# A change to a kernel

A Trainium2 kernel in raw Bass. Each change is traced through the code before it is run; then its result is given, and at the end why.

## The inputs

From the reference program:

~~~python
kernel_name = 'mk_seq_preln_d1_jaxref_r2_b5c8cb'
~~~

The reference program's inputs, by name, type and shape:

~~~text
L0_attn_x: float32 [4, 2048, 512]
L0_attn_conv_w: float32 [512, 1, 4]
L0_attn_conv_b: float32 [512]
L0_attn_Win: float32 [512, 80]
L0_attn_b_in: float32 [80]
L0_attn_Wout: float32 [16, 512]
L0_attn_b_out: float32 [512]
L0_attn_A_log: float32 [16]
L0_ffn_w_router: float32 [512, 64]
L0_ffn_b_router: float32 [64]
L0_ffn_we_gate: float32 [64, 512, 256]
L0_ffn_we_up: float32 [64, 512, 256]
L0_ffn_we_down: float32 [64, 256, 512]
L0_ffn_ws_gate: float32 [512, 256]
L0_ffn_ws_up: float32 [512, 256]
L0_ffn_ws_down: float32 [256, 512]
~~~

## The kernel

This version passes the check below. Parts that the changes do not touch are left out, as marked.

~~~python
from contextlib import ExitStack
import concourse.bass as bass
from concourse import mybir
ALU = mybir.AluOpType
ACT = mybir.ActivationFunctionType
AX = mybir.AxisListType
F32 = mybir.dt.float32
F32R = mybir.dt.float32r
BF16 = mybir.dt.bfloat16
I32 = mybir.dt.int32
U32 = mybir.dt.uint32
P = 128
B, L, D = 4, 2048, 512
T = B * L
DC = D // P
N_STATE, TAPS = 16, 4
PROJ = 3 * N_STATE
E, F, TOPK = 64, 256, 8
FC = F // P
GROUPS, TOP_GROUPS = 8, 4
GSIZE = E // GROUPS
ROUTED_SCALE = 2.5
LN_EPS = 1e-5
A_EPS = 1e-4
ROW = D + E
NB = T // P
TILES = T * TOPK // P + E
TABLE = (TILES // P + 1) * P
SUB = 4
WSLOTS = 4
UNROLL, SHORT = 8, 4
NEG = -3.0e38
class Shared:
    pass
def after(eng, sem, count):
    if not isinstance(count, int) or count > 0:
        eng.wait_ge(sem, count)
# ... lines 38 to 42 left out
def constants(nc, k):
    with ExitStack() as ctx:
        ahead_i = ctx.enter_context(nc.sbuf_tensor("ahead_i", [NB, NB], I32))
        ahead = ctx.enter_context(nc.sbuf_tensor("ahead", [NB, NB], F32))
        left_i = ctx.enter_context(nc.sbuf_tensor("left_i", [NB, P], I32))
        row_i = ctx.enter_context(nc.sbuf_tensor("row_i", [P, TABLE], I32))
        rank_i = ctx.enter_context(nc.sbuf_tensor("rank_i", [P, TABLE], I32))
        slot_i = ctx.enter_context(nc.sbuf_tensor("slot_i", [NB, P], I32))
        block_i = ctx.enter_context(nc.sbuf_tensor("block_i", [NB, 1], I32))
        block_f = ctx.enter_context(nc.sbuf_tensor("block_f", [NB, 1], F32))
        in_group = ctx.enter_context(nc.sbuf_tensor("in_group", [NB, 1], F32))
        is_first = ctx.enter_context(nc.sbuf_tensor("is_first", [NB, 1], F32))
        step = ctx.enter_context(nc.sbuf_tensor("step", [NB, 1], F32))
        made = ctx.enter_context(nc.semaphore("consts_made"))
        cleared = ctx.enter_context(nc.semaphore("consts_cleared"))
        dve_made = ctx.enter_context(nc.semaphore("consts_dve_made"))
        R = B * N_STATE
        block = ctx.enter_context(nc.Block())
        @block.gpsimd
        def _(pool):
            nc.gpsimd.memset(k.bias_raw[:], 0.0).then_inc(cleared, 1)
            nc.gpsimd.memset(k.ident[:], 0.0).then_inc(cleared, 1)
            nc.gpsimd.memset(k.tri[:], 1.0).then_inc(cleared, 1)
            nc.gpsimd.memset(k.neg_tri[:], -1.0).then_inc(cleared, 1)
            nc.gpsimd.memset(k.nhalf[:], -0.5)
            nc.gpsimd.memset(k.euler[:], 2.718281828459045)
            nc.gpsimd.iota(ahead_i[:], [[1, NB]], base=0, channel_multiplier=-1).then_inc(made, 1)
            nc.gpsimd.iota(left_i[:], [[0, P]], base=NB, channel_multiplier=-1).then_inc(made, 1)
            nc.gpsimd.iota(slot_i[:], [[1, P]], base=0, channel_multiplier=0).then_inc(made, 1)
            nc.gpsimd.iota(block_i[:], [[0, 1]], base=0, channel_multiplier=1).then_inc(made, 1)
            nc.gpsimd.iota(row_i[:], [[1, TABLE]], base=0, channel_multiplier=0).then_inc(made, 1)
            nc.gpsimd.iota(rank_i[:], [[P, TABLE]], base=0, channel_multiplier=1).then_inc(made, 1)
            nc.gpsimd.iota(k.tile_i[:], [[P, TILES // P + 1]], base=0, channel_multiplier=1).then_inc(made, 1)
            pool.wait_ge(cleared, 4)
            nc.gpsimd.affine_select(out=k.ident[:], in_=k.ident[:], compare_op=ALU.not_equal, fill=1.0,
                                    base=0, pattern=[[-1, P]], channel_multiplier=1).then_inc(made, 1)
            for tri in (k.tri, k.neg_tri):
                nc.gpsimd.affine_select(out=tri[:], in_=tri[:], compare_op=ALU.is_ge, fill=0.0,
                                        base=0, pattern=[[1, P]], channel_multiplier=-1).then_inc(made, 1)
        @block.vector
        def _(dve):
            nc.vector.memset(k.zeros[:], 0.0).then_inc(dve_made, 1)
            nc.vector.memset(k.wout_raw[:], 0.0).then_inc(dve_made, 1)
            nc.vector.memset(k.last_weight[:], 1.0)
            dve.wait_ge(made, 7)
            nc.vector.tensor_scalar(ahead[:], ahead_i[:], 0.0, None, ALU.max)
            nc.vector.tensor_copy(k.left[:], left_i[:])
            nc.vector.tensor_copy(k.slot_row[:], slot_i[:])
            nc.vector.tensor_copy(k.tile_row[:], row_i[:])
            nc.vector.tensor_copy(k.rank_row[:], rank_i[:])
            nc.vector.tensor_copy(k.tile_f[:], k.tile_i[:])
            nc.vector.tensor_copy(block_f[:], block_i[:])
            dve.drain()
            nc.vector.tensor_scalar(k.last_weight[:, P - 1:P], k.rank_row[:, 0:1], 1.0, None, ALU.add)
            nc.vector.tensor_copy(k.ahead[:], ahead[:])
            nc.vector.tensor_scalar(k.is_ahead[:], ahead[:], 1.0, None, ALU.min)
            nc.vector.tensor_scalar(block_i[:], block_i[:], SUB - 1, None, ALU.bitwise_and)
            nc.vector.tensor_scalar(is_first[:], block_f[:], 0.0, float((SUB - 1) * L - P), ALU.is_equal, ALU.mult)
            dve.drain()
            nc.vector.tensor_copy(in_group[:], block_i[:])
            dve.drain()
            nc.vector.tensor_scalar(step[:], in_group[:], 0.0, float(P - SUB * L), ALU.is_equal, ALU.mult)
            dve.drain()
            nc.vector.scalar_tensor_tensor(out=step[:], in0=step[:], scalar=float(L), in1=is_first[:], op0=ALU.add,
                                           op1=ALU.add)
            dve.drain()
            nc.vector.tensor_copy(k.ranks[:, :, P + 1], step[:].to_broadcast([NB, E]))
        @block.sync
        def _(sp):
            sp.wait_ge(dve_made, 1)
            sp.dma_start(k.router_bias[:], k.b_router.partition_broadcast(P)).then_inc(k.wout_loaded, 16)
            sp.dma_start(k.rows[T:T + P, :], k.zeros[:]).then_inc(k.zeros_stored, 16)
            sp.dma_start(k.out[T:T + P, :], k.zeros[:, 0:D]).then_inc(k.zeros_stored, 16)
def ssm_inputs(nc, k):
    QT = 4
    QL = L // QT
    HB = 64
    with ExitStack() as ctx:
        def sb(name, shape, dt=F32):
            return ctx.enter_context(nc.sbuf_tensor(name, shape, dt))
        def ps(name, shape, dt=F32):
            return ctx.enter_context(nc.psum_tensor(name, shape, dt))
        def sem(name):
            return ctx.enter_context(nc.semaphore("a_" + name))
# ... lines 127 to 168 left out
        NT = L // P
        H = L // 2
# ... lines 171 to 211 left out
        def _(pool):
            with pool.Fori(0, B * QT // 2) as n:
                for half in range(2):
                    pool.wait_ge(var_ready, 2 * n + half + 1)
                    nc.gpsimd.tensor_tensor(rstd[:, half], var_eps[:], k.nhalf[:], ALU.pow).then_inc(rstd_ready, 1)
# ... lines 217 to 333 left out
        def _(act):
# ... lines 335 to 340 left out
            act.dma_start(b_pair[N_STATE:PROJ, :], k.b_in[N_STATE:5 * N_STATE].rearrange("(n j) -> n j", j=2)) \
                .then_inc(w_loaded, 16)
            for j, w in enumerate((k.ws_gate, k.ws_up)):
                act.dma_start(k.w_gu[:, j, :, :], w.rearrange("(p c) f -> p c f", c=DC)).then_inc(k.shared_loaded, 16)
            act.dma_start(k.w_down[:], k.ws_down.rearrange("(p c) d -> p c d", c=FC)).then_inc(k.shared_loaded, 16)
# ... lines 346 to 405 left out
def scan_states(nc, k):
    R = B * N_STATE
    H = L // 2
    with ExitStack() as ctx:
        def sb(name, shape, dt=F32):
            return ctx.enter_context(nc.sbuf_tensor("s_" + name, shape, dt))
        def sem(name):
            return ctx.enter_context(nc.semaphore("s_" + name))
# ... lines 414 to 449 left out
        def _(sp):
            for at in range(0, P, N_STATE):
                sp.dma_start(a_log[at:at + N_STATE, :], k.A_log.unsqueeze(1)).then_inc(a_loaded, 16)
            def load(j, half, sem):
                rows = k.proj[half, j].rearrange("b n l -> (b n) l")
                for late in range(2):
                    sp.dma_start(part[R * late:R * late + R, j - 1, half, :],
                                 rows[:, H * late:H * late + H]).then_inc(sem, 16)
            sp.wait_ge(k.last_stored, 16 * 4)
            for j in (1, 2):
                for half in range(2):
                    load(j, half, loaded_bc)
            sp.wait_ge(k.zeros_stored, 32)
        @block.gpsimd
        def _(pool):
            nc.gpsimd.memset(half_col[:], 0.5)
            nc.gpsimd.memset(minus_one[:], -1.0)
            pool.wait_ge(a_loaded, P)
            nc.gpsimd.tensor_tensor(e_a[:], k.euler[:], a_log[:], ALU.pow).then_inc(exp_ready, 1)
            pool.drain()
            nc.gpsimd.memset(k.states[R:P, 1, :].bitcast(F32), 1.0)
            pool.drain()
            pool.wait_ge(w_high_ready, 2)
            nc.gpsimd.tensor_tensor(k.wout_low[0:R], k.wout_raw[0:R], k.wout_high[0:R].bitcast(F32), ALU.subtract)
            pool.drain()
            nc.gpsimd.tensor_tensor(k.wout_low[R + 32:P], k.bias_raw[R + 32:P], k.wout_low[R + 32:P].bitcast(F32),
                                    ALU.subtract)
            pool.drain()
            pool.wait_ge(loaded_bc, 16 * 8)
            for x in range(2):
                nc.gpsimd.tensor_tensor(part[:, x, 0, :], part[:, x, 0, :], part[:, x, 1, :],
                                        ALU.add).then_inc(bc_ready, 1)
        @block.scalar
        def _(act):
            act.wait_ge(delta_ready, 1)
            nc.scalar.activation(t0[:], delta[:], ACT.Abs)
            act.drain()
            nc.scalar.activation(t1[:], t0[:], ACT.Sigmoid).then_inc(act_step, 1)
            act.drain()
            nc.scalar.activation(t2[:], t1[:], ACT.Ln).then_inc(log_ready, 1)
            act.drain()
            nc.scalar.activation(t3[:], t2[:], ACT.Sigmoid).then_inc(log_ready, 1)
            act.wait_ge(k.wout_loaded, 16 * (4 * B + 1))
            nc.scalar.copy(k.wout_high[:], k.wout_raw[:]).then_inc(w_high_ready, 1)
            nc.scalar.copy(k.wout_low[R:P], k.bias_raw[R:P]).then_inc(w_high_ready, 1)
            act.wait_ge(softplus_ready, 1)
            act.wait_ge(small_ready, 2)
            nc.scalar.activation(t1[:], t0[:], ACT.Sigmoid, scale=neg_e_a[:]).then_inc(act_step, 1)
            nc.scalar.activation(t2[:], t0[:], ACT.Identity, scale=sixth[:], bias=half_col[:]).then_inc(affine_ready, 1)
            act.drain()
            nc.scalar.activation(t4[:], t1[:], ACT.Identity, scale=2.0, bias=minus_one[:]).then_inc(affine_ready, 1)
            act.wait_ge(product_ready, 1)
            nc.scalar.activation(t2[:], t2[:], ACT.Identity, scale=is_small[:], bias=is_small[:]).then_inc(affine_ready, 1)
            for late in range(2):
                act.wait_ge(states_made, late + 1)
                for copy in range(2):
                    nc.scalar.copy(k.states[0:R, copy, H * late:H * late + H],
                                   t3[0:R, :] if late == 0 else t0[0:R, :]).then_inc(high_ready, 1)
# ... lines 508 to 514 left out
            nc.vector.tensor_tensor(k.w_down_low[:], k.w_down[:], k.w_down_high[:].bitcast(F32), ALU.subtract)
            v.wait_ge(exp_ready, 1)
            nc.vector.tensor_scalar(is_big[:], e_a[:], A_EPS, None, ALU.is_ge)
            nc.vector.tensor_scalar(is_small[:], e_a[:], A_EPS, None, ALU.is_lt)
            nc.vector.tensor_scalar(neg_e_a[:], e_a[:], -1.0, None, ALU.mult).then_inc(small_ready, 1)
            nc.vector.tensor_scalar(neg_small[:], e_a[:], A_EPS, -1.0, ALU.min, ALU.mult)
            v.drain()
            nc.vector.tensor_tensor(a_safe[:], e_a[:], is_small[:], ALU.max)
            nc.vector.tensor_scalar(sixth[:], neg_small[:], 1.0 / 6.0, None, ALU.mult).then_inc(small_ready, 1)
            v.drain()
            nc.vector.reciprocal(scale_big[:], a_safe[:])
            v.drain()
            nc.vector.tensor_scalar(scale_big[:], scale_big[:], is_big[:], -1.0, ALU.mult, ALU.mult)
            v.wait_ge(log_ready, 2)
            nc.vector.reciprocal(t4[:], t3[:])
            v.drain()
            nc.vector.scalar_tensor_tensor(out=t4[:], in0=t4[:], scalar=-1.0, in1=t1[:], op0=ALU.add, op1=ALU.mult)
            v.drain()
            nc.vector.scalar_tensor_tensor(out=t4[:], in0=t4[:], scalar=-1.0, in1=t2[:], op0=ALU.add, op1=ALU.add)
            v.drain()
            nc.vector.scalar_tensor_tensor(out=t0[:], in0=delta[:], scalar=0.0, in1=t4[:], op0=ALU.max,
                                           op1=ALU.subtract).then_inc(softplus_ready, 1)
            v.drain()
            v.wait_ge(act_step, 2)
            nc.vector.tensor_scalar(t3[:], t1[:], -1.0, 1.0, ALU.mult, ALU.add)
            v.drain()
            nc.vector.reciprocal(t3[:], t3[:])
            v.wait_ge(affine_ready, 1)
            nc.vector.scalar_tensor_tensor(out=t2[:], in0=t2[:], scalar=neg_small[:], in1=t0[:], op0=ALU.mult,
                                           op1=ALU.mult).then_inc(product_ready, 1)
            v.drain()
            v.wait_ge(affine_ready, 2)
            nc.vector.tensor_tensor(t1[:], t1[:], t3[:], ALU.mult)
            nc.vector.scalar_tensor_tensor(out=t4[:], in0=t4[:], scalar=scale_big[:], in1=t3[:], op0=ALU.mult,
                                           op1=ALU.mult)
            v.drain()
            v.wait_ge(affine_ready, 3)
            nc.vector.tensor_tensor(t4[:], t4[:], t2[:], ALU.add)
            v.drain()
            v.wait_ge(bc_ready, 2)
            nc.vector.tensor_tensor(t4[:], t4[:], bm, ALU.mult)
            v.drain()
            nc.vector.tensor_tensor_scan(t2[0:R, :], t1[0:R, :], t4[0:R, :], 0.0, ALU.mult, ALU.add)
            v.drain()
            nc.vector.tensor_copy(carry[R:P, :], t2[0:R, H - 1:H])
            nc.vector.tensor_tensor(t3[0:R, :], cm[0:R], t2[0:R, :], ALU.mult).then_inc(states_made, 1)
            v.drain()
            nc.vector.tensor_tensor_scan(t2[R:P, :], t1[R:P, :], t4[R:P, :], carry[R:P, :], ALU.mult, ALU.add)
            v.drain()
            nc.vector.tensor_tensor(t0[0:R, :], cm[R:P], t2[R:P, :], ALU.mult).then_inc(states_made, 1)
            v.drain()
            for late in range(2):
                cols = slice(H * late, H * late + H)
                v.wait_ge(high_ready, 2 * late + 1)
                nc.vector.tensor_tensor(k.states[R:P, 0, cols], t3[0:R, :] if late == 0 else t0[0:R, :],
                                        k.states[0:R, 0, cols].bitcast(F32), ALU.subtract)
def token_tiles(nc, k):
    G = L // P
    with ExitStack() as ctx:
        def sb(name, shape, dt=F32):
            return ctx.enter_context(nc.sbuf_tensor("t_" + name, shape, dt))
        def ps(name, shape, dt=F32):
            return ctx.enter_context(nc.psum_tensor("t_" + name, shape, dt))
        def sem(name):
            return ctx.enter_context(nc.semaphore("t_" + name))
        x_in = sb("x_in", [P, SUB, D])
        chs = sb("chs", [P, 2, 2, P], F32R)
        x1 = sb("x1", [P, 2, SUB, D])
        stats = sb("stats", [P, SUB, 6])
        moments = sb("moments", [P, SUB, 2])
        var_eps = sb("var_eps", [P, SUB])
        rstd = sb("rstd", [P, SUB])
        shift = sb("shift", [P, SUB])
        xn = sb("xn", [P, 2, SUB, D])
        xT = sb("xT", [P, 2, DC, P])
        xT_high = sb("xT_high", [P, 2, DC, P], F32R)
        xT_low = sb("xT_low", [P, 2, DC, P], F32R)
        sig = sb("sig", [P, 2, F])
        silu = sb("silu", [P, 2, F])
        h = sb("h", [P, 2, F])
        hT_high = sb("hT_high", [P, 2, FC, P], F32R)
        hT_low = sb("hT_low", [P, 2, FC, P], F32R)
        y_out = sb("y_out", [P, SUB, D])
        scores = sb("scores", [P, 2, SUB, E])
        biased = sb("biased", [P, SUB, E])
        hi4 = sb("hi4", [P, SUB, GROUPS, 4])
        lo4 = sb("lo4", [P, SUB, GROUPS, 4])
        hi2 = sb("hi2", [P, SUB, GROUPS, 2])
        mid2 = sb("mid2", [P, SUB, GROUPS, 2])
        lo2 = sb("lo2", [P, SUB, GROUPS, 2])
        hi1 = sb("hi1", [P, SUB, GROUPS])
        mid1 = sb("mid1", [P, SUB, GROUPS])
        lo1 = sb("lo1", [P, SUB, GROUPS])
        gscore = sb("gscore", [P, SUB, GROUPS])
        gsorted = sb("gsorted", [P, SUB, GROUPS])
        g_above = sb("g_above", [P, SUB, GROUPS])
        g_tied = sb("g_tied", [P, SUB, GROUPS])
        n_above = sb("n_above", [P, SUB])
        ones8 = sb("ones8", [P, GROUPS])
        g_rank = sb("g_rank", [P, SUB, GROUPS])
        g_open = sb("g_open", [P, SUB, GROUPS])
        masked = sb("masked", [P, SUB, E])
        top = sb("top", [P, SUB, TOPK])
        struck = sb("struck", [P, SUB, E])
        chosen = sb("chosen", [P, 2, SUB, E], BF16)
        picked = sb("picked", [P, SUB, E])
        partial = sb("partial", [P, SUB, E // 2])
        total = sb("total", [P, SUB])
        inverse = sb("inverse", [P, SUB])
        weights = sb("weights", [P, SUB, E])
        counts = sb("counts", [E, 2, SUB, P], BF16)
        ps_y = ps("ps_y", [P, D])
        ps_x = ps("ps_x", [P, DC, P])
        ps_r = ps("ps_r", [P, SUB, E])
        ps_h = ps("ps_h", [P, FC, P])
        ps_gu = [ps(f"ps_gu{i}", [P, 2, F]) for i in range(2)]
        ps_o = ps("ps_o", [P, D])
        ps_count = ps("ps_count", [E, SUB, P])
        first_y = (ps_y[:], ps_o[:], ps_gu[0][:].rearrange("p j f -> p (j f)"), ps_gu[1][:].rearrange("p j f -> p (j f)"))
        x_loaded = [sem(f"x_loaded{i}") for i in range(SUB)]
        chs_ready = sem("chs_ready")
        y_done = sem("y_done")
        x1_made = sem("x1_made")
        var_ready = sem("var_ready")
        rstd_ready = sem("rstd_ready")
        shift_ready = sem("shift_ready")
        normed = sem("normed")
        xn_stored = [sem(f"xn_stored{i}") for i in range(2)]
        xt_done = sem("xt_done")
        xT_ready = sem("xT_ready")
        xT_high_ready = sem("xT_high_ready")
        xT_low_ready = sem("xT_low_ready")
        r_done = sem("r_done")
        scored = sem("scored")
        gu_done = sem("gu_done")
        sig_ready = sem("sig_ready")
        h_made = sem("h_made")
        ht_done = sem("ht_done")
        hT_high_ready = sem("hT_high_ready")
        hT_low_ready = sem("hT_low_ready")
        o_done = sem("o_done")
        out_made = sem("out_made")
        out_stored = [sem(f"out_stored{i}") for i in range(SUB)]
        chosen_ready = sem("chosen_ready")
        weights_ready = sem("weights_ready")
        weights_stored = sem("weights_stored")
        counted = sem("counted")
        counts_kept = sem("counts_kept")
        counts_stored = [sem(f"counts_stored{i}") for i in range(2)]
        ranks_loaded = sem("ranks_loaded")
        block = ctx.enter_context(nc.Block())
        rows = k.rows[0:T, :].rearrange("(b j p) d -> b j p d", j=G, p=P)
        out = k.out[0:T, :].rearrange("(b j p) d -> b j p d", j=G, p=P)
        def walk(eng, step):
            def pair(n, first, last):
                for half in range(2):
                    g = 2 * n + half
                    behind = half if first else 2
                    ahead = 1 - half if last else 2
                    for s in range(SUB):
                        step(g, half, s, behind, ahead)
            pair(0, True, False)
            pair(1, False, False)
            with eng.Fori(2, G // 2 - 1) as n:
                pair(n, False, False)
            pair(G // 2 - 1, False, True)
        @block.sync
        def _(sp):
            def load_x(g, s):
                sp.wait_ge(x1_made, SUB * g + s + 1)
                sp.dma_start(x_in[:, s, :], k.x_blocks[s, g]).then_inc(x_loaded[s], 16)
            def store_xn(g, half, s):
                sp.wait_ge(normed, SUB * g + s + 1)
                sp.dma_start(rows[s, g, :, 0:D], xn[:, half, s, :]).then_inc(xn_stored[half], 16)
            def store_weights(g):
                sp.wait_ge(weights_ready, g + 1)
                for s in range(SUB):
                    sp.dma_start(rows[s, g, :, D:ROW], weights[:, s, :]).then_inc(weights_stored, 16)
            def store_counts(g, half):
                sp.wait_ge(counts_kept, g + 1)
                sp.dma_start(k.counts[bass.ds(SUB * g, SUB)].rearrange("s e t -> e s t"), counts[:, half]) \
                    .then_inc(counts_stored[half], 16)
            def load_ranks(at, to):
                sp.dma_start(k.ranks[at:to, :, 0:P], k.counts[at:to]).then_inc(ranks_loaded, 16)
            def store_out(g, s):
                sp.wait_ge(out_made, SUB * g + s + 2)
                sp.dma_start(out[s, g], y_out[:, s, :]).then_inc(out_stored[s], 16)
            def step(g, half, s, behind, ahead):
                if ahead >= 2:
                    load_x(g + 2, s)
                if ahead >= 1 and s >= 2:
                    for t in (2 * s - 4, 2 * s - 3):
                        store_xn(g + 1, 1 - half, t)
                if s >= 2:
                    store_out(g, s - 2)
                elif behind >= 1:
                    store_out(g - 1, s + 2)
                if s == 0 and behind >= 2:
                    store_weights(g - 2)
                if s == 2 and behind >= 2:
                    store_counts(g - 2, half)
            for g in range(2):
                for s in range(SUB):
                    load_x(g, s)
            for s in range(SUB):
                store_xn(0, 0, s)
            walk(sp, step)
            for s in (SUB - 2, SUB - 1):
                store_out(G - 1, s)
            for half in range(2):
                sp.wait_ge(counts_stored[half], 16 * (G // 2 - 1))
            load_ranks(0, SUB * (G - 2))
            for half, g in enumerate((G - 2, G - 1)):
                store_counts(g, half)
            for half in range(2):
                sp.wait_ge(counts_stored[half], 16 * G // 2)
            load_ranks(SUB * (G - 2), NB)
            for g in (G - 2, G - 1):
                store_weights(g)
            for s in range(SUB):
                sp.wait_ge(out_stored[s], 16 * G)
            for half in range(2):
                sp.wait_ge(xn_stored[half], 16 * SUB * G // 2)
            sp.wait_ge(weights_stored, 16 * SUB * G)
            sp.wait_ge(ranks_loaded, 32)
        @block.gpsimd
        def _(pool):
            def deviation(g):
                pool.wait_ge(var_ready, g + 1)
                after(pool, normed, SUB * g)
                nc.gpsimd.tensor_tensor(rstd[:], var_eps[:], k.nhalf[:], ALU.pow).then_inc(rstd_ready, 1)
            def weigh(g, half):
                pool.wait_ge(chosen_ready, g + 1)
                after(pool, weights_ready, g)
                nc.gpsimd.tensor_tensor(picked[:], scores[:, half], chosen[:, half], ALU.mult)
                pool.drain()
                nc.gpsimd.tensor_tensor(partial[:], picked[:, :, 0:E // 2], picked[:, :, E // 2:E], ALU.add)
                pool.drain()
                width = E // 4
                while width >= 1:
                    nc.gpsimd.tensor_tensor(partial[:, :, 0:width], partial[:, :, 0:width],
                                            partial[:, :, width:2 * width], ALU.add)
                    pool.drain()
                    width //= 2
                nc.gpsimd.tensor_scalar(total[:], partial[:, :, 0], 1e-20, 1.0 / ROUTED_SCALE, ALU.add, ALU.mult)
                pool.drain()
                nc.gpsimd.tensor_tensor(total[:], total[:], inverse[:], ALU.pow)
                pool.drain()
                after(pool, weights_stored, 16 * SUB * g)
                nc.gpsimd.tensor_tensor(weights[:], picked[:], total[:].unsqueeze(2).to_broadcast([P, SUB, E]),
                                        ALU.mult).then_inc(weights_ready, 1)
            def step(g, half, s, behind, ahead):
                if s == 1 and ahead >= 1:
                    deviation(g + 1)
                if s == SUB - 1 and behind >= 1:
                    weigh(g - 1, 1 - half)
            nc.gpsimd.memset(inverse[:], -1.0)
            pool.drain()
            deviation(0)
            walk(pool, step)
            weigh(G - 1, 1)
        @block.tensor
        def _(pe):
            pe.sem_inc(xt_done, 2 * SUB)
            pe.sem_inc(gu_done, 2)
            pe.sem_inc(ht_done, 2)
            pe.sem_inc(o_done, 2)
            def ssm_out(g, half, s):
                if s == 0:
                    pe.wait_ge(chs_ready, g + 1)
                if isinstance(g, int) and g == 0:
                    bank = first_y[s]
                else:
                    bank = ps_y
                    pe.wait_ge(x1_made, SUB * g + s + SUB)
                nc.tensor.matmul(bank[:], chs[:, half, 0, :], k.wout_high[:, s, :], start=True,
                                 stop=False)
                nc.tensor.matmul(bank[:], chs[:, half, 1, :], k.wout_low[:, s, :], start=False,
                                 stop=True).then_inc(y_done, 1)
            def turn_x(g, half, s):
                i = SUB * g + s
                pe.wait_ge(normed, i + 1)
                pe.wait_ge(xT_low_ready, i + 1)
                chunks = xn[:, half, s, :].rearrange("p (q c) -> p c q", c=DC)
                for c in range(DC):
                    last = nc.tensor.transpose(ps_x[:, c, :], chunks[:, c, :], k.ident[:])
                last.then_inc(xt_done, 1)
            def gate_up(g, s, turned):
                i = SUB * g + s
                pe.wait_ge(xT_high_ready, i + 2)
                pe.wait_ge(h_made, i + 1)
                for j, (x, w) in enumerate(((xT_high, k.w_gu_high), (xT_high, k.w_gu_low), (xT_low, k.w_gu_high))):
                    if x is xT_low:
                        if turned:
                            turn_h(*turned)
                        pe.wait_ge(xT_low_ready, i + 2)
                    for c in range(DC):
                        last = nc.tensor.matmul(ps_gu[s % 2][:], x[:, s % 2, c, :], w[:, :, c, :],
                                                start=(j == 0 and c == 0), stop=(j == 2 and c == DC - 1))
                last.then_inc(gu_done, 1)
            def route(g, s):
                i = SUB * g + s
                pe.wait_ge(xT_ready, i + 2)
                pe.wait_ge(scored, i + 1)
                for c in range(DC):
                    last = nc.tensor.matmul(ps_r[:, s, :], xT[:, s % 2, c, :],
                                            k.w_r[:, c, :], start=(c == 0), stop=(c == DC - 1))
                last.then_inc(r_done, 1)
            def down(g, s):
                i = SUB * g + s
                pe.wait_ge(hT_high_ready, i + 2)
                pe.wait_ge(out_made, i + 1)
                for j, (x, w) in enumerate(((hT_high, k.w_down_high), (hT_high, k.w_down_low), (hT_low, k.w_down_high))):
                    if x is hT_low:
                        pe.wait_ge(hT_low_ready, i + 2)
# ... lines 830 to 896 left out
            def copy_states(g, half):
                after(act, y_done, SUB * (g - 1))
                nc.scalar.copy(chs[:, half], k.states[:, :, bass.ds(P * g, P)].bitcast(F32)).then_inc(chs_ready, 1)
# ... lines 900 to 966 left out
        def _(v):
# ... lines 968 to 1012 left out
            def finish(g, half, s):
                i = SUB * g + s
                v.wait_ge(o_done, i + 3)
                after(v, out_stored[s], 16 * g)
                nc.vector.tensor_tensor(y_out[:, s, :], x1[:, half, s, :], ps_o[:], ALU.add).then_inc(out_made, 1)
            def group_halves(g, half):
                v.wait_ge(scored, SUB * (g + 1) + SUB)
# ... lines 1020 to 1125 left out
def tile_table(nc, k):
    Q = TILES // P + 1
    with ExitStack() as ctx:
        def sb(name, shape, dt=F32):
            return ctx.enter_context(nc.sbuf_tensor("q_" + name, shape, dt))
# ... lines 1131 to 1136 left out
        this = sb("this", [P, Q])
        before = sb("before", [P, Q])
        expert = sb("expert", [P, Q])
        order = sb("order", [P, Q])
# ... lines 1141 to 1164 left out
        def ps(name, shape):
            return ctx.enter_context(nc.psum_tensor("q_" + name, shape, F32))
# ... lines 1167 to 1172 left out
        made = ctx.enter_context(nc.semaphore("q_made"))
        stored = ctx.enter_context(nc.semaphore("q_stored"))
        pairs_stored = ctx.enter_context(nc.semaphore("q_pairs_stored"))
        totalled = ctx.enter_context(nc.semaphore("q_totalled"))
        upto_made = ctx.enter_context(nc.semaphore("q_upto_made"))
        upto_turned = ctx.enter_context(nc.semaphore("q_upto_turned"))
        of_tile_made = ctx.enter_context(nc.semaphore("q_of_tile_made"))
        begins_made = ctx.enter_context(nc.semaphore("q_begins_made"))
        spread_out = ctx.enter_context(nc.semaphore("q_spread_out"))
        block = ctx.enter_context(nc.Block())
        @block.vector
        def _(v):
# ... lines 1185 to 1211 left out
            nc.vector.scalar_tensor_tensor(out=of_tile[:], in0=this_row[:], scalar=ends[:], in1=of_tile[:],
                                           op0=ALU.is_lt, op1=ALU.mult).then_inc(of_tile_made, 1)
            nc.vector.tensor_copy(begins_row[:], begins[:].to_broadcast([E, P])).then_inc(begins_made, 1)
            v.wait_ge(totalled, 3)
            nc.vector.tensor_scalar(base[:], ps_base[:], begins[:], None, ALU.add).then_inc(begins_made, 1)
            nc.vector.tensor_copy(k.ranks[:, :, P], ps_step[:])
            v.drain()
            for q in range(Q):
                for j, (tile, what, of) in enumerate(((this, expert, ones), (this, order, used),
                                                      (before, order_before, used), (this, first, tiles))):
                    nc.vector.scalar_tensor_tensor(out=scrap[:, 4 * q + j, :], in0=upto[:], scalar=tile[:, q:q + 1],
                                                   in1=of[:], op0=ALU.is_le, op1=ALU.mult, accum_out=what[:, q:q + 1])
            nc.vector.tensor_tensor(order_of[:], order_of[:], used[:], ALU.subtract)
            v.drain()
            nc.vector.tensor_scalar(two_before[:], order[:], -2.0, None, ALU.add)
            nc.vector.tensor_scalar(reused[:], order[:], 2.0, None, ALU.is_ge)
            v.drain()
            for q in range(Q):
                nc.vector.scalar_tensor_tensor(out=scrap[:, 4 * Q + q, :], in0=order_of[:],
                                               scalar=two_before[:, q:q + 1], in1=tiles[:], op0=ALU.is_lt,
                                               op1=ALU.mult, accum_out=freed[:, q:q + 1])
            nc.vector.tensor_copy(order_i[:], order[:])
            nc.vector.tensor_tensor(order_before[:], order_before[:], order[:], ALU.not_equal)
            nc.vector.tensor_scalar(before[:], k.tile_f[:], 0.0, None, ALU.is_equal)
            v.drain()
            nc.vector.tensor_tensor(first[:], first[:], k.tile_f[:], ALU.subtract)
            nc.vector.tensor_scalar(place_i[:], order_i[:], WSLOTS - 1, None, ALU.bitwise_and)
            nc.vector.tensor_tensor(new[:], order_before[:], before[:], ALU.max)
            v.drain()
            nc.vector.tensor_tensor(first[:], first[:], alive[:], ALU.mult)
            nc.vector.tensor_copy(place[:], place_i[:])
            nc.vector.scalar_tensor_tensor(out=new[:], in0=expert[:], scalar=2.0, in1=new[:], op0=ALU.mult, op1=ALU.add)
            v.drain()
            nc.vector.scalar_tensor_tensor(out=table[:, :, 0], in0=new[:], scalar=float(WSLOTS), in1=place[:],
                                           op0=ALU.mult, op1=ALU.add)
            nc.vector.scalar_tensor_tensor(out=table[:, :, 1], in0=first[:], scalar=1.0, in1=k.tile_f[:],
                                           op0=ALU.add, op1=ALU.add)
            nc.vector.tensor_copy(pairs[:, :, 0], place[:])
            nc.vector.tensor_copy(pairs[:, :, 1], expert[:])
            nc.vector.scalar_tensor_tensor(out=table[:, :, 2], in0=freed[:], scalar=1.0, in1=reused[:],
                                           op0=ALU.add, op1=ALU.add)
            v.drain().then_inc(made, 1)
            for i, (at, to) in enumerate(((0, 512), (512, TABLE))):
                v.wait_ge(spread_out, 2 * i + 2)
                nc.vector.scalar_tensor_tensor(out=k.begin[:, at:to], in0=k.tile_row[0:NB, at:to], scalar=float(-P),
                                               in1=ps_begin[i][:, 0:to - at], op0=ALU.mult, op1=ALU.add)
                nc.vector.tensor_tensor(k.rank[:, at:to], k.rank_row[:, at:to], ps_first[i][:, 0:to - at], ALU.subtract)
            by_eight = pairs_row[:].rearrange("o (m s) f -> o m s f", s=UNROLL)
            by_four = pairs_row[:].rearrange("o (m s) f -> o m s f", s=SHORT)
            packed_eight = k.packed[:].rearrange("o (m s) -> o m s", s=UNROLL)
            packed_four = k.packed[:].rearrange("o (m s) -> o m s", s=SHORT)
            v.wait_ge(pairs_stored, 32)
            for t in range(UNROLL - 2, 0, -1):
                nc.vector.scalar_tensor_tensor(
                    out=places[:], in0=by_eight[:, :, UNROLL - 1, 0] if t == UNROLL - 2 else places[:],
                    scalar=float(WSLOTS), in1=by_eight[:, :, t, 0], op0=ALU.mult, op1=ALU.add)
                if t >= SHORT:
                    nc.vector.scalar_tensor_tensor(
                        out=experts[:], in0=by_four[:, :, SHORT - 1, 1] if t == UNROLL - 2 else experts[:],
                        scalar=float(E), in1=by_four[:, :, t - SHORT, 1], op0=ALU.mult, op1=ALU.add)
                v.drain()
            nc.vector.scalar_tensor_tensor(out=packed_eight[:, :, 0], in0=places[:], scalar=float(WSLOTS),
                                           in1=by_eight[:, :, 0, 0], op0=ALU.mult, op1=ALU.add)
            nc.vector.tensor_copy(packed_four[:, :, 1], experts[:])
        @block.tensor
        def _(pe):
            totals = k.ranks[:, :, P - 1]
            nc.tensor.matmul(ps_total[:], k.left[:], totals, start=True, stop=True).then_inc(totalled, 1)
            nc.tensor.matmul(ps_base[:], totals, k.ahead[:], start=True, stop=True).then_inc(totalled, 1)
            nc.tensor.matmul(ps_step[:], k.is_ahead[:], totals, start=True, stop=True).then_inc(totalled, 1)
            pe.wait_ge(upto_made, 1)
            nc.tensor.transpose(ps_turned[:, 0, :], upto[:], k.ident[:])
            nc.tensor.transpose(ps_turned[:, 1, :], tiles[:], k.ident[:]).then_inc(upto_turned, 1)
            pe.wait_ge(of_tile_made, 1)
            pe.wait_ge(begins_made, 2)
            for i, (at, to) in enumerate(((0, 512), (512, TABLE))):
                nc.tensor.matmul(ps_begin[i][:, 0:to - at], base[:], of_tile[:, at:to], start=True,
                                 stop=True).then_inc(spread_out, 1)
                nc.tensor.matmul(ps_first[i][:, 0:to - at], begins_row[:], of_tile[:, at:to], start=True,
                                 stop=True).then_inc(spread_out, 1)
        @block.sync
        def _(sp):
            sp.wait_ge(made, 1)
            sp.dma_start(k.pairs.rearrange("(q p) f -> p q f", p=P), pairs[:]).then_inc(pairs_stored, 16)
            sp.dma_start(k.table.rearrange("(q p) f -> p q f", p=P), table[:]).then_inc(stored, 16)
            sp.wait_ge(pairs_stored, 16)
            sp.dma_start(pairs_row[:], k.pairs.unsqueeze(0)).then_inc(pairs_stored, 16)
            sp.wait_ge(stored, 16)
            sp.dma_start(k.tiles[:], k.table.rearrange("t f -> (t f)").unsqueeze(0)).then_inc(stored, 16)
            sp.wait_ge(stored, 32)
def expert_tiles(nc, k):
    XS, YS = 8, 8
    AHEAD_FIND, AHEAD_IDS, AHEAD_X = 12, 7, 5
    AHEAD_W, WS = 6, 4
    RETIRE = 3
    with ExitStack() as ctx:
        def sb(name, shape, dt=F32):
            return ctx.enter_context(nc.sbuf_tensor("e_" + name, shape, dt))
        def ps(name, shape, dt=F32):
            return ctx.enter_context(nc.psum_tensor("e_" + name, shape, dt))
        def sem(name):
            return ctx.enter_context(nc.semaphore("e_" + name))
        W = 2 * DC * F + FC * D
        DOWN = 2 * DC * F
        w_raw = sb("w_raw", [P, 2, W])
        w_high = sb("w_high", [P, WSLOTS, W], F32R)
        w_low = sb("w_low", [P, WSLOTS, W], F32R)
        x_ids = sb("x_ids", [P, UNROLL], U32)
        y_ids = sb("y_ids", [P, UNROLL], U32)
        x = sb("x", [P, XS, ROW])
        weight = sb("weight", [P, UNROLL])
        xT_high = sb("xT_high", [P, 2, DC, P], F32R)
        xT_low = sb("xT_low", [P, 2, DC, P], F32R)
        silu = sb("silu", [P, 2, F])
        h = sb("h", [P, 2, F])
        hT_high = sb("hT_high", [P, 2, FC, P], F32R)
        hT_low = sb("hT_low", [P, 2, FC, P], F32R)
        y = sb("y", [P, YS, D])
        past = sb("past", [NB, SHORT, P], BF16)
        rest = sb("rest", [P, SHORT])
        below = sb("below", [P, 2, P])
        tokens = sb("tokens", [P, SHORT])
        tile_ids = sb("tile_ids", [P, TABLE])
        ps_x = ps("ps_x", [P, DC, P])
        ps_gu = [ps(f"ps_gu{i}", [P, 2, F]) for i in range(2)]
        ps_h = ps("ps_h", [P, FC, P])
        ps_find = [ps(f"ps_find{i}", [P, 2, P + 2]) for i in range(2)]
        ps_y = [ps(f"ps_y{i}", [P, D]) for i in range(2)]
        w_loaded = [sem(f"w_loaded{i}") for i in range(WS)]
        marked = sem("marked")
        found = sem("found")
        picked = sem("picked")
        ids_ready = sem("ids_ready")
        gathered = [sem(f"gathered{i}") for i in range(XS)]
        added = [sem(f"added{i}") for i in range(YS)]
        retired = sem("retired")
        pool_begun = sem("pool_begun")
        sp_begun = sem("sp_begun")
        act_begun = sem("act_begun")
        dve_begun = sem("dve_begun")
        xt_done = sem("xt_done")
        PARTS = (slice(0, DOWN), slice(DOWN, W))
        w_high_ready = [sem(f"w_high_ready{part}") for part in range(2)]
        w_low_ready = [sem(f"w_low_ready{part}") for part in range(2)]
        xT_high_ready = sem("xT_high_ready")
        xT_low_ready = sem("xT_low_ready")
        weight_ready = sem("weight_ready")
        gu_done = sem("gu_done")
        silu_ready = sem("silu_ready")
        h_made = sem("h_made")
        ht_done = sem("ht_done")
        hT_high_ready = sem("hT_high_ready")
        hT_low_ready = sem("hT_low_ready")
        y_done = sem("y_done")
        y_made = sem("y_made")
        block = ctx.enter_context(nc.Block())
        def walk(eng, step):
            for s in range(UNROLL):
                step(s, s)
            with eng.Fori(1, TILES // UNROLL - 1) as n:
                for s in range(UNROLL):
                    step(UNROLL * n + s, s)
            for s in range(UNROLL):
                step(TILES - UNROLL + s, s)
        def short_walk(eng, step):
# ... lines 1377 to 1386 left out
        def exists(i):
            return not isinstance(i, int) or 0 <= i < TILES
        def entry(eng, i, field, most):
            return eng.value_load(k.tiles[0:1, bass.ds(3 * i + field, 1)], min_val=min(field, 1),
                                  max_val=most)
        class Words:
            def __init__(self, eng):
                self.eng, self.held = eng, [None] * UNROLL
# ... lines 1395 to 1398 left out
            def place(self, s):
                return self.held[s][0]
            def is_new(self, s):
                return (self.held[s][1] & WSLOTS) > 0
            def expert(self, s):
                return self.held[s][1] // (2 * WSLOTS)
# ... lines 1405 to 1409 left out
        def _(sp):
            words = Words(sp)
            def load_weights(i, s):
                words.load(i, s)
                e = sp.snap(words.expert(s), min_val=0, max_val=E - 1)
                half = sp.snap(words.place(s) & 1)
                after(sp, w_high_ready[0], i - WS + 1)
                sp.wait_ge(w_low_ready[1], entry(sp, i, 2, TILES + 2))
                sp.sem_inc(sp_begun, 1)
                for at, w in ((0, k.we_gate), (DC * F, k.we_up), (DOWN, k.we_down)):
                    sp.dma_start(w_raw[:, bass.ds(half, 1), at:at + DC * F],
                                 w[bass.ds(e, 1)].rearrange("o (p c) f -> p o (c f)", p=P),
                                 cond=words.is_new(s)).then_inc(w_loaded[s % WS], 16)
            def retire(i, s):
                sp.wait_ge(added[s % YS], 16 // YS * (i - s % YS) + 16)
                sp.sem_inc(retired, 1)
            def step(i, s):
                if exists(i - RETIRE):
                    retire(i - RETIRE, (s - RETIRE) % UNROLL)
                if exists(i + AHEAD_W):
                    load_weights(i + AHEAD_W, (s + AHEAD_W) % UNROLL)
            sp.sem_inc(retired, 1)
            for i in range(AHEAD_W):
                load_weights(i, i)
            walk(sp, step)
            for i in range(RETIRE, 0, -1):
                retire(TILES - i, UNROLL - i)
        @block.gpsimd
        def _(pool):
            def gather(i, s):
                pool.wait_ge(ids_ready, i + 1)
                after(pool, xt_done, i - XS + 1)
                after(pool, weight_ready, i - XS + 1)
                pool.sem_inc(pool_begun, 1)
                pool.indirect_dma_start(x[:, s % XS, :], None, k.rows, bass.IndirectOffsetOnAxis(x_ids[:, s:s + 1], 0)) \
                    .then_inc(gathered[s % XS], 16)
            def add(i, s):
                first = entry(pool, i, 1, TILES)
                pool.wait_ge(y_made, i + 1)
                pool.wait_ge(retired, first)
                pool.sem_inc(pool_begun, 1)
                pool.indirect_dma_start(k.out, bass.IndirectOffsetOnAxis(y_ids[:, s:s + 1], 0), y[:, s % YS, :], None,
                                        compute_op=ALU.add).then_inc(added[s % YS], 16)
            def step(i, s):
                if exists(i + AHEAD_X):
                    gather(i + AHEAD_X, (s + AHEAD_X) % UNROLL)
                if exists(i - 2):
                    add(i - 2, (s - 2) % UNROLL)
            for i in range(AHEAD_X):
                gather(i, i)
            walk(pool, step)
            for i in (2, 1):
                add(TILES - i, UNROLL - i)
            for j in range(YS):
                pool.wait_ge(added[j], 16 * TILES // YS)
        @block.tensor
        def _(pe):
# ... lines 1467 to 1470 left out
            def read(word, i):
                pe.reg_load(word, k.packed[0:1, bass.ds(i, 1)])
            def place_of(s):
                word = pe.snap(places[0 if s >= 0 else 1], min_val=0, max_val=WSLOTS ** UNROLL - 1)
                return pe.snap((word // WSLOTS ** (s % UNROLL)) & (WSLOTS - 1))
# ... lines 1476 to 1482 left out
            def expert_of(t):
                word = pe.snap(experts, min_val=0, max_val=E ** SHORT - 1)
                return pe.snap((word // E ** t) & (E - 1), min_val=0, max_val=E - 1)
            def find(i, experts):
                pe.wait_ge(marked, i + SHORT)
                after(pe, picked, i)
                for t, e in enumerate(experts):
                    last = nc.tensor.matmul(ps_find[t // 2][:, t % 2, :], past[:, t, :],
                                            k.ranks[:, bass.ds(e, 1), :].rearrange("j o t -> j (o t)"), start=True,
# ... lines 1492 to 1599 left out
            def take_ids(i, column):
                act.wait_ge(picked, i + 1)
                nc.scalar.copy(x_ids[:, bass.ds(column, 1)], tile_ids[:, bass.ds(i, 1)]).then_inc(ids_ready, 1)
# ... lines 1603 to 1697 left out
            words.load(0, 0)
            split_low(0, 0, 0)
            keep_low(0, 0)
            short_walk(v, step)
            keep_h_low(TILES - 1, SHORT - 1)
            for i in (2, 1):
                scale(TILES - i, SHORT - i, UNROLL - i)
def program(nc, x, conv_w, conv_b, Win, b_in, Wout, b_out, A_log, w_router, b_router,
            we_gate, we_up, we_down, ws_gate, ws_up, ws_down, out):
    with ExitStack() as ctx:
        def sb(name, shape, dt=F32):
            return ctx.enter_context(nc.sbuf_tensor(name, shape, dt))
        k = Shared()
        k.x_blocks = x.rearrange("b (j p) d -> b j p d", p=P)
        k.conv_w = conv_w
        k.conv_b = conv_b
        k.Win = Win
        k.b_in = b_in
        k.Wout = Wout
        k.b_out = b_out
        k.A_log = A_log
        k.w_router = w_router
        k.b_router = b_router
        k.we_gate = we_gate
        k.we_up = we_up
        k.we_down = we_down
        k.ws_gate = ws_gate
        k.ws_up = ws_up
        k.ws_down = ws_down
        k.out = out
        k.proj = nc.dram_tensor("ssm_proj", [2, PROJ // N_STATE, B, N_STATE, L], F32).ap()
        k.rows = nc.dram_tensor("token_rows", [T + P, ROW], F32).ap()
        k.counts = nc.dram_tensor("rank_counts", [NB, E, P], BF16).ap()
        k.pairs = nc.dram_tensor("tile_pairs", [(TILES // P + 1) * P, 2], F32).ap()
        k.table = nc.dram_tensor("tile_table", [(TILES // P + 1) * P, 3], I32).ap()
        k.ident = sb("ident", [P, P])
        k.slot_row = sb("slot_row", [NB, P])
        k.last_weight = sb("last_weight", [P, P])
        k.ranks = sb("ranks", [NB, E, P + 2], BF16)
        k.begin = sb("begin", [NB, TABLE])
        k.rank = sb("rank", [P, TABLE])
        k.tiles = sb("tiles", [1, TABLE * 3], I32)
        k.packed = sb("packed", [1, TABLE], I32)
        with ExitStack() as early:
            def sb(name, shape, dt=F32):
                return early.enter_context(nc.sbuf_tensor(name, shape, dt))
            k.tri = sb("tri", [P, P], BF16)
            k.neg_tri = sb("neg_tri", [P, P], BF16)
            k.ahead = sb("ahead_bf", [NB, NB], BF16)
            k.is_ahead = sb("is_ahead", [NB, NB], BF16)
            k.left = sb("left", [NB, P], BF16)
            k.nhalf = sb("nhalf", [P, SUB])
            k.euler = sb("euler", [P, 1])
            k.tile_i = sb("tile_i", [P, TILES // P + 1], I32)
            k.tile_f = sb("tile_f", [P, TILES // P + 1])
            k.tile_row = sb("tile_row", [P, TABLE])
            k.rank_row = sb("rank_row", [P, TABLE])
            k.router_bias = sb("router_bias", [P, E])
            k.shared_rows = sb("shared_rows", [P, DC * (L + 2)], F32R)
            k.states = k.shared_rows[:, 0:2 * L].rearrange("p (c l) -> p c l", c=2)
            k.wout_high, k.wout_low = (k.shared_rows[:, at:at + B * D].rearrange("p (b d) -> p b d", b=B)
                                       for at in (2 * L, 2 * L + B * D))
            k.w_gu_high = sb("w_gu_high", [P, 2, DC, F], F32R)
            k.w_gu_low = sb("w_gu_low", [P, 2, DC, F], F32R)
            k.w_down_high = sb("w_down_high", [P, FC, D], F32R)
            k.w_down_low = sb("w_down_low", [P, FC, D], F32R)
            k.w_r = sb("w_r", [P, DC, E])
            k.wout_loaded = early.enter_context(nc.semaphore("wout_loaded"))
            k.shared_loaded = early.enter_context(nc.semaphore("shared_loaded"))
            k.delta_loaded = early.enter_context(nc.semaphore("delta_loaded"))
            k.last_stored = early.enter_context(nc.semaphore("last_stored"))
            k.delta_parts = k.w_gu_low[:].bitcast(F32).rearrange("p j c f -> p (j c f)").rearrange("p (h l) -> p h l", h=2)
            k.zeros_stored = early.enter_context(nc.semaphore("zeros_stored"))
            with ExitStack() as raw:
                k.zeros, k.wout_raw, k.bias_raw, k.w_gu, k.w_down = (
                    raw.enter_context(nc.sbuf_tensor(name, shape, F32)) for name, shape in
                    (("zeros", [P, ROW]), ("wout_raw", [P, B, D]), ("bias_raw", [P, B, D]),
                     ("w_gu", [P, 2, DC, F]), ("w_down", [P, FC, D])))
                k.proj_rows = raw.enter_context(nc.sbuf_tensor("proj_rows", [P, L + 1], F32))
                constants(nc, k)
                ssm_inputs(nc, k)
                scan_states(nc, k)
            token_tiles(nc, k)
            tile_table(nc, k)
        expert_tiles(nc, k)
_INS = ["L0_attn_x", "L0_attn_conv_w", "L0_attn_conv_b", "L0_attn_Win", "L0_attn_b_in", "L0_attn_Wout", "L0_attn_b_out",
        "L0_attn_A_log", "L0_ffn_w_router", "L0_ffn_b_router", "L0_ffn_we_gate", "L0_ffn_we_up", "L0_ffn_we_down",
        "L0_ffn_ws_gate", "L0_ffn_ws_up", "L0_ffn_ws_down"]
def kernel(**inputs):
    import numpy as np
    import concourse.bacc as bacc
    from concourse.bass_utils import run_bass_kernel_spmd
    nc = bacc.Bacc("TRN2", target_bir_lowering=False, num_devices=1)
    arrays, args = {}, []
    for name in _INS:
        a = np.ascontiguousarray(inputs[name])
        arrays["in_" + name] = a
        args.append(nc.dram_tensor("in_" + name, a.shape, mybir.dt.from_np(a.dtype), kind="ExternalInput").ap())
    args.append(nc.dram_tensor("out_0", (T + P, D), F32, kind="ExternalOutput").ap())
    program(nc, *args)
    result = run_bass_kernel_spmd(nc, [arrays], core_ids=[0])
    return result.results[0]["out_0"][:T].reshape(B, L, D)
~~~

## The check

Each version is built for the chip and then run in the instruction-level simulator with its race detector on. The run must end, and the outputs must be finite and agree with the reference within bounds. A version can fail by a data race, a semaphore race, a deadlock, NaN or inf, wrong values, a read of memory that it has not written, or a refusal by the build. The simulator fills memory that was never written with NaN and refuses most reads of bytes that still belong to an earlier tile.

## Change 1, to the kernel above

~~~diff
--- before.py
+++ after.py
@@ -594,7 +594,7 @@
         h = sb("h", [P, 2, F])
         hT_high = sb("hT_high", [P, 2, FC, P], F32R)
         hT_low = sb("hT_low", [P, 2, FC, P], F32R)
-        y_out = sb("y_out", [P, SUB, D])
+        y_out = k.y_out
         scores = sb("scores", [P, 2, SUB, E])
         biased = sb("biased", [P, SUB, E])
         hi4 = sb("hi4", [P, SUB, GROUPS, 4])
@@ -621,7 +621,7 @@
         partial = sb("partial", [P, SUB, E // 2])
         total = sb("total", [P, SUB])
         inverse = sb("inverse", [P, SUB])
-        weights = sb("weights", [P, SUB, E])
+        weights = k.weights
         counts = sb("counts", [E, 2, SUB, P], BF16)
         ps_y = ps("ps_y", [P, D])
         ps_x = ps("ps_x", [P, DC, P])
@@ -654,10 +654,10 @@
         hT_low_ready = sem("hT_low_ready")
         o_done = sem("o_done")
         out_made = sem("out_made")
-        out_stored = [sem(f"out_stored{i}") for i in range(SUB)]
+        out_stored = k.out_stored
         chosen_ready = sem("chosen_ready")
         weights_ready = sem("weights_ready")
-        weights_stored = sem("weights_stored")
+        weights_stored = k.weights_stored
         counted = sem("counted")
         counts_kept = sem("counts_kept")
         counts_stored = [sem(f"counts_stored{i}") for i in range(2)]
@@ -719,23 +719,20 @@
             for s in range(SUB):
                 store_xn(0, 0, s)
             walk(sp, step)
-            for s in (SUB - 2, SUB - 1):
-                store_out(G - 1, s)
+            store_out(G - 1, SUB - 2)
+            store_weights(G - 2)
             for half in range(2):
                 sp.wait_ge(counts_stored[half], 16 * (G // 2 - 1))
             load_ranks(0, SUB * (G - 2))
-            for half, g in enumerate((G - 2, G - 1)):
-                store_counts(g, half)
+            store_counts(G - 2, 0)
+            store_out(G - 1, SUB - 1)
+            store_counts(G - 1, 1)
             for half in range(2):
                 sp.wait_ge(counts_stored[half], 16 * G // 2)
             load_ranks(SUB * (G - 2), NB)
-            for g in (G - 2, G - 1):
-                store_weights(g)
-            for s in range(SUB):
-                sp.wait_ge(out_stored[s], 16 * G)
+            store_weights(G - 1)
             for half in range(2):
                 sp.wait_ge(xn_stored[half], 16 * SUB * G // 2)
-            sp.wait_ge(weights_stored, 16 * SUB * G)
             sp.wait_ge(ranks_loaded, 32)
         @block.gpsimd
         def _(pool):
@@ -1291,6 +1288,9 @@
                                  stop=True).then_inc(spread_out, 1)
         @block.sync
         def _(sp):
+            for sent in k.out_stored:
+                sp.wait_ge(sent, 16 * (L // P))
+            sp.wait_ge(k.weights_stored, 16 * SUB * (L // P))
             sp.wait_ge(made, 1)
             sp.dma_start(k.pairs.rearrange("(q p) f -> p q f", p=P), pairs[:]).then_inc(pairs_stored, 16)
             sp.dma_start(k.table.rearrange("(q p) f -> p q f", p=P), table[:]).then_inc(stored, 16)
@@ -1777,6 +1777,10 @@
                 constants(nc, k)
                 ssm_inputs(nc, k)
                 scan_states(nc, k)
+            k.out_stored = [early.enter_context(nc.semaphore(f"out_stored{i}")) for i in range(SUB)]
+            k.weights_stored = early.enter_context(nc.semaphore("weights_stored"))
+            k.y_out = sb("y_out", [P, SUB, D])
+            k.weights = sb("weights", [P, SUB, E])
             token_tiles(nc, k)
             tile_table(nc, k)
         expert_tiles(nc, k)
~~~

### Trace

1. Hunks in order.
- `y_out = k.y_out` and `weights = k.weights`: two SBUF buffers, [P, 4, 512] F32 (8192 bytes) and [P, 4, 64] F32 (1024 bytes), now owned by `early`.
- `out_stored = k.out_stored`, `weights_stored = k.weights_stored`: five semaphores, also owned by `early`.
- SP tail of `token_tiles`: new order is out(15,2), weights(14), count waits, ranks 0:56, counts(14), out(15,3), counts(15), count waits, ranks 56:64, weights(15). The final waits on `out_stored` and `weights_stored` go.
- SP in `tile_table`: those waits are placed first, at 16*(L // P) and 16*SUB*(L // P).
- `program`: allocation after `raw` closes and before `token_tiles`.

2. Names and allocation. Inside `with ExitStack() as early`, `sb` is redefined to enter on `early`, so both tensors last through `tile_table`. `raw` has closed before they are entered, so the stack order is kept. `k.y_out`, `k.weights` and the semaphores are set before `token_tiles(nc, k)` reads them. Shapes and dtype equal the old ones. No printed code uses `k.weights` or `k.y_out` otherwise. The names lose their `t_` prefix; among the printed allocations no other "y_out", "weights" or "out_stored0" occurs.

3. Space. `token_tiles` holds the same set as before, in a different order. `tile_table` gains 9216 bytes, but in that scope the other large token buffers are gone: x_in 8 KiB, x1 16 KiB, xn 16 KiB, xT with its two halves 12 KiB. Known holders there are about 34 KiB of permanent tensors and about 64 KiB in `early`. That is far below roughly 208 KiB for the printed part; some `q_` sizes are left out, but the gap is large.

4. Does the new placement land on bytes still in flight? The two buffers can take the place of `k.zeros` and `k.wout_raw` in `raw`. The stores that read `zeros` are closed by `sp.wait_ge(k.zeros_stored, 32)` in `scan_states`. Loads into the raw output weights are closed by `act.wait_ge(k.wout_loaded, 16 * (4 * B + 1))`. Token buffers already began at that same boundary. The first writers are DVE in `finish` for `y_out` and Pool in `weigh` for `weights`, both before the SP stores that wait on `out_made` and `weights_ready`.

5. SP tail by numbers, G = 16. The walk at g=15 issues:
- s=0: out(14,2) and weights(13);
- s=1: out(14,3);
- s=2: out(15,0) and counts(13);
- s=3: out(15,1).

The tail's `store_out(15, 2)` waits `out_made` for 60+2+2 = 64. `finish(15, ., 2)` needs `out_stored[2]` at 240, fed by out(14,2), already issued.

6. Can `store_weights(14)`, now ahead of everything else but out(15,2), hang SP? It waits `weights_ready` for 15. Pool runs `weigh(14)` at g=15, s=3 and needs `chosen_ready` 15 and `weights_stored` 16*4*14 = 896, which is weights(0) to weights(13), all issued. No deviation remains, since `ahead` is 0 at the last half. So Pool needs nothing from the SP tail for `weigh(14)`. The `out_stored` waits of DVE's `finish` need only SP work of the walk: `finish(15, ., 3)` needs `out_stored[3]` at 240, fed by out(14,3), issued there. `keep_counts` is partly left out; with two `counts` halves, a refill for g=14 needs the store of 12 and for g=15 the store of 13, both in the walk. No cycle appears.

7. `weigh(15)` waits `weights_stored` for 960, which needs weights(14). That store is now issued earlier than before, and its wait depends on `weigh(14)` only. SP then waits `weights_ready` 16 for weights(15), last. The chain is linear: 14 made, 14 stored, 15 made, 15 stored.

8. Does `store_out(15, 3)` between counts(14) and counts(15) block anyone? It waits `out_made` 65. `finish(15, ., 3)` has its slot from step 6. A refill's wait on `counts_stored` is on stores from the walk, not on counts(14) or counts(15), which have no later refill. Whether counts(15) is kept before or after that finish, both progress without the SP tail.

9. Do rank loads read finished DRAM? `load_ranks(0, 56)` follows waits of 16*7 = 112 on each half: even g 0 to 12 and odd g 1 to 13. At that point only seven stores per half have been issued, so a full 112 is unambiguous. `load_ranks(56, 64)` follows 128 on both, after counts(14) and counts(15). `ranks_loaded` 32 is still awaited. The Trainium skill's DMA page warns that two DMAs sharing one semaphore can fill an intermediate count; here each threshold equals all that was issued.

10. Which protection left with the removed waits? The stores of `y_out` and `weights` may be reading during `tile_table`. Their source bytes stay allocated in `early`, so no `q_` tensor overlaps them, and no printed `tile_table` line writes them. Their DRAM targets are `k.out` and `k.rows`; `tile_table` uses `k.pairs` and `k.table`. `xn`, `counts` and `ranks` still have their closing waits in the token block, so memory freed there is quiet.

11. Is the late wait complete? `sp.wait_ge(sent, 16 * 16)` is 256: one store per g for each s, sixteen in all. `weights_stored` at 1024 is 4 stores times 16 g times 16. Totals match, so neither a hang nor an early pass. The waits sit before `made`; DVE produces `made` with no need of SP, and its `pairs_stored` wait comes after `made`. PE waits only on DVE. No cycle.

12. `expert_tiles` reuses the `early` bytes, gathers from `k.rows` and accumulates into `k.out`. The DMA page says an accumulate beside another write loses data, and only the full semaphore count means landed. SP has met both counts inside the `tile_table` block, before the next block starts and before the semaphores are released. The new semaphores are released at the close of `early`, after their only waiters (Pool, DVE, SP) are finished, in the same way as `k.last_stored`, whose SP wait is printed.

13. Weighing: no fault followed. The riskiest new access is the store from `weights` and `y_out` still in flight in `tile_table`, with `expert_tiles` later reusing those bytes and adding to `k.out`. It is closed by `sp.wait_ge(sent, 16 * (L // P))` and `sp.wait_ge(k.weights_stored, 16 * SUB * (L // P))`. Remaining doubt lies in left-out DVE lines and a possible name clash. The forecast is a pass.

Verdict before the run: it passes the check (chance of passing: 89 in 100).

### Result

The version passed the check.

## Why change 1 passed

A near version failed with a data race:

~~~text
RaceCondition: Single-core race (core 0)
READ(tile_table) without proper synchronization with prior op WRITE(tile_table) that updates out_stored3 to 272, but this READ only waited on out_stored3 >= 256. Both are SDMA packets (numbered per (queue, engine) ring, over the whole run, in the order their producers registered them): prior is packets on HWDGE queue of SP (qSPDynamicHW) engines 0,1,2,3,4,5,6,7,8,9,10,11,12,13,14,15 (#382 on engine 0); current is packets on HWDGE queue of SP (qSPDynamicHW) engines 0 (#384 on engine 0): the two DMAs spray these bytes over their engines differently (or the simulator does not know which engine mo [cut]
[cut]
~~~

From that version to this one:

~~~diff
--- before.py
+++ after.py
@@ -1289,6 +1289,6 @@
         @block.sync
         def _(sp):
-            for stored in k.out_stored:
-                sp.wait_ge(stored, 16 * (L // P))
+            for sent in k.out_stored:
+                sp.wait_ge(sent, 16 * (L // P))
             sp.wait_ge(k.weights_stored, 16 * SUB * (L // P))
             sp.wait_ge(made, 1)
~~~

`tile_table` names a semaphore `stored` and uses it for the DRAM round trip: `table[:]` goes to `k.table` with `.then_inc(stored, 16)`, then `sp.wait_ge(stored, 16)` precedes the load of `k.tiles`. The added loop stands in the same Python function, before those lines. It binds `sent`, so `stored` still means `q_stored`, counting from 0. The wait for 16 therefore needs the table store to land.

The near version wrote `for stored in k.out_stored`. After the loop, `stored` was the last element, `out_stored3`, already at 16 * 16 = 256. The table store then raised it to 272, while `sp.wait_ge(stored, 16)` and even the later `sp.wait_ge(stored, 32)` were met at once. The message says this: the write "updates out_stored3 to 272", the read "only waited on out_stored3 >= 256".

The rebinding rule comes from the code, as Python scoping; the lack of order between the two DMAs comes from the message and from the Trainium skill's DMA page, where only the full completion count orders a DMA that reads what an earlier one wrote. A stale table on a chip is likely for the near version, but not run. The moved waits keep full totals, 256 per `out_stored` and 1024 for `weights_stored`.

The trace in hindsight. The forecast was right, but no step looked at what name the new loop binds. Step 11 comes nearest: it recounts 256 and 1024 correctly and looks for cycles, yet never asks which semaphore `stored` denotes afterwards. Step 2, where it looks for a clash, tests only tensor and semaphore name strings, and step 13 leaves "a possible name clash" open. The conclusions of steps 5 to 9 and 12 hold on recount and close the tail order and the later reuse.

Step 3 is false in one number: "about 34 KiB of permanent tensors" comes to 33536 bytes, 32.75 KiB; the margin stands. Step 6 and step 8 rest partly on left-out DVE lines, step 11 on the left-out start of the `tile_table` DVE block. The pass settles in the simulator that these neither deadlock nor clash in name.

To carry over. When waits are moved into another function as a loop, check that the loop variable does not rebind a semaphore or buffer name used later in that function; if it does, follow every later `then_inc` and `wait_ge` on it with the count it already holds.
